# A change to a kernel

A Trainium2 kernel in raw Bass. Each change is traced through the code before it is run; then its result is given, and at the end why.

## The inputs

From the reference program:

~~~python
kernel_name = 'mk_decoder_postln_d4_seqx_r4_c4b520'
~~~

The reference program's inputs, by name, type and shape:

~~~text
x: float32 [8, 256, 256]
ctx_1024: float32 [8, 77, 256]
L0_attn_qkv_w: float32 [256, 768]
L0_attn_qkv_b: float32 [768]
L0_attn_w1_write: float32 [256, 64]
L0_attn_w2_write: float32 [256, 64]
L0_attn_w1_read: float32 [256, 64]
L0_attn_w2_read: float32 [256, 64]
L0_attn_kv_geo_w: float32 [256, 512]
L0_attn_out_w: float32 [256, 256]
L0_attn_out_b: float32 [256]
L0_attn_kv_gate: float32 []
L0_attn_mem_scale: float32 [16]
L0_attn_decay_logits: float32 [16]
L0_xattn_ln1_w: float32 [256]
L0_xattn_ln1_b: float32 [256]
L0_xattn_ln2_w: float32 [256]
L0_xattn_ln2_b: float32 [256]
L0_xattn_Wq: float32 [256, 1024]
L0_xattn_Wkv: float32 [256, 2048]
L0_xattn_Wo: float32 [1024, 256]
L0_ffn_router_w: float32 [256, 8]
L0_ffn_w1: float32 [8, 256, 256]
L0_ffn_w2: float32 [8, 256, 256]
L0_ffn_shared_gate_up: float32 [256, 512]
L0_ffn_shared_down: float32 [256, 256]
L0_ffn_shared_gate_w: float32 [256, 1]
L1_attn_Wq: float32 [256, 256]
L1_attn_bq: float32 [256]
L1_attn_Wk: float32 [256, 256]
L1_attn_bk: float32 [256]
L1_attn_Wv: float32 [256, 256]
L1_attn_bv: float32 [256]
L1_xattn_ln1_g: float32 [256]
L1_xattn_ln1_b: float32 [256]
L1_xattn_ln2_g: float32 [256]
L1_xattn_ln2_b: float32 [256]
L1_xattn_Wq: float32 [256, 1024]
L1_xattn_Wkv: float32 [256, 2048]
L1_xattn_Wo: float32 [1024, 256]
L1_ffn_expert_sel: float32 [16, 256]
L1_ffn_keys: float32 [16, 256, 64]
L1_ffn_values: float32 [16, 64, 256]
L1_ffn_route_scale: float32 [1]
L2_attn_Wq_w: float32 [256, 256]
L2_attn_Wq_b: float32 [256]
L2_attn_Wk_w: float32 [256, 256]
L2_attn_Wk_b: float32 [256]
L2_attn_Wv_w: float32 [256, 256]
L2_attn_Wv_b: float32 [256]
L2_attn_Wo_w: float32 [256, 256]
L2_attn_Wo_b: float32 [256]
L2_xattn_Wq: float32 [256, 256]
L2_xattn_bq: float32 [256]
L2_xattn_Wk: float32 [256, 256]
L2_xattn_bk: float32 [256]
L2_xattn_Wv: float32 [256, 256]
L2_xattn_bv: float32 [256]
L2_xattn_Wp: float32 [256, 256]
L2_xattn_bp: float32 [256]
L2_ffn_rhs: float32 [256, 256]
L3_attn_W_in: float32 [1024, 256]
L3_attn_b_in: float32 [1024]
L3_attn_W_gate: float32 [512, 256]
L3_attn_b_gate: float32 [512]
L3_attn_W_out: float32 [256, 512]
L3_attn_b_out: float32 [256]
L3_attn_A_log: float32 [512, 16]
L3_attn_B_mat: float32 [512, 16]
L3_attn_C_mat: float32 [512, 16]
L3_attn_D_vec: float32 [512]
L3_xattn_Wq: float32 [256, 256]
L3_xattn_bq: float32 [256]
L3_xattn_Wk: float32 [256, 256]
L3_xattn_bk: float32 [256]
L3_xattn_Wv: float32 [256, 256]
L3_xattn_bv: float32 [256]
L3_xattn_Wo: float32 [256, 256]
L3_xattn_bo: float32 [256]
L3_ffn_gate_w: float32 [256, 8]
L3_ffn_w1: float32 [8, 256, 1024]
L3_ffn_w2: float32 [8, 1024, 256]
~~~

## The kernel

This version passes the check below. Parts that the changes do not touch are left out, as marked.

~~~python
from collections import namedtuple
from contextlib import ExitStack
import numpy as np
import concourse.bass as bass
from concourse import mybir
F32 = mybir.dt.float32
BF16 = mybir.dt.bfloat16
I32 = mybir.dt.int32
U32 = mybir.dt.uint32
ALU = mybir.AluOpType
ACT = mybir.ActivationFunctionType
AX = mybir.AxisListType
P = 128
B = 8
# ... lines 15 to 25 left out
MASKED = -1e30
BANK = 512
# ... lines 28 to 52 left out
CONST = columns([("ident", 128), ("causal", 128), ("causal_t", 128), ("block", 128), ("tri", 128), ("ones", 128),
                 ("steps", 256), ("past", 256), ("iota", 16), ("neg_half", 16), ("half", 64), ("row", 1),
                 ("head", HT), ("line_head", H), ("even", 1), ("odd", 1), ("sel", 3 * H), ("count", P)])
# ... lines 56 to 77 left out
def part(image, table, name, chunks=None):
    at, n = table[name]
    v = image[:, at:at + n]
    return v.rearrange("p (c n) -> p c n", c=chunks) if chunks else v
def tail_dve(nc, S, dve, meanwhile=None):
# ... lines 83 to 99 left out
def pool_rstd(nc, S, pool):
# ... lines 101 to 104 left out
    nc.gpsimd.tensor_tensor(S.rstd[:], S.rstd[:], part(S.const, CONST, "neg_half")[:, 0:TT], ALU.pow)\
# ... lines 106 to 119 left out
def tail_act(nc, S, act, slot, b):
# ... lines 121 to 123 left out
    nc.scalar.activation(S.x_t[:, :, bass.ds(b * T, T)],
                         S.O[:, slot, :].rearrange("p (c t) -> p c t", c=C), ACT.Copy).then_inc(S.o_free[slot], 1)
def pool_residual(nc, S, pool, b, bias=None):
# ... lines 127 to 135 left out
def dve_output(nc, S, dve, slot, meanwhile=None):
# ... lines 137 to 152 left out
Marks = namedtuple("Marks", "setup pads v_sb v_full k_full k_sb k_dma q_full q_sb q_dma s_full max_done neg_full neg_sb "
                            "neg_dma st_full exp_done pv_full attn_ready y_full yn_ready yt_full xt_done ln_stat "
                            "rstd_ready xres_ready y_read c_in c_stat c_rstd cn_ready cnt_sb first_done x_done xa_done xd_done halves_sb sums_read xa_full "
# ... lines 156 to 161 left out
def settle(engine, mark, total):
    engine.wait_ge(mark, total)
    engine.sem_inc(mark, -total)
# ... lines 165 to 171 left out
def cross16(nc, S, k, scale, first):
    W, TB, M = S.arena[k % 2], PACK[k], S.marks
    used = sum(n for _, n in TB.values())
    NK = B * CTX
    with ExitStack() as ctx:
        def sb(name, shape, dt=F32):
            return ctx.enter_context(nc.sbuf_tensor(f"{name}_{k}", shape, dt))
# ... lines 179 to 185 left out
        rec = sb("rec", [P, C * T])
# ... lines 187 to 217 left out
        def _(pe):
# ... lines 219 to 276 left out
            def product(b, t):
# ... lines 278 to 291 left out
                if t == 1:
                    last.then_inc(M.pv_full, 1)
# ... lines 294 to 365 left out
        def _(act):
            bk_even, bk_odd = part(W, TB, "bk_even"), part(W, TB, "bk_odd")
            even, odd = part(S.const, CONST, "even"), part(S.const, CONST, "odd")
# ... lines 369 to 378 left out
            def maxima(b):
                act.wait_ge(M.neg_full, b + 1)
                nc.scalar.activation(neg_t[:], S_q[0:H, 0:T], ACT.Copy).then_inc(M.neg_sb, 1)
            def transposed(b):
                act.wait_ge(M.yt_full, b + 1)
                y = S_y if b < B - 1 else S_q
                nc.scalar.activation(S.x_t[:, :, b * T:(b + 1) * T], y.rearrange("p (c t) -> p c t", c=C), ACT.Copy)\
                    .then_inc(M.xt_done, 1)
            act.wait_ge(S.weights_ready[k], 16)
            for t in range(C):
                act.wait_ge(M.k_full, t + 1)
                nc.scalar.activation(k_nat[:, t, :], S.R[:, t, 0:NK], ACT.Identity, bias=bk_odd[:, t:t + 1], scale=odd).then_inc(M.k_sb, 1)
            act.wait_ge(M.setup, 1)
            queries(0)
            for t in range(C):
                nc.scalar.activation(k_pad[:, 2 * t, :], S.R[:, t, 0:NK], ACT.Identity, bias=bk_even[:, t:t + 1], scale=even)\
# ... lines 395 to 413 left out
        def _(dve):
# ... lines 415 to 421 left out
            def quotient(b):
                dve.wait_ge(M.pv_full, b + 1)
                nc.vector.reciprocal(rec[:], S_den)
                dve.drain()
                nc.vector.tensor_tensor(attn_t[:, b % 2, :, :].rearrange("p c t -> p (c t)"), S_num, rec[:], ALU.mult)\
# ... lines 427 to 481 left out
            settle(dve, M.pv_full, B)
# ... lines 483 to 486 left out
        def _(pool):
# ... lines 488 to 497 left out
            for b in range(B):
# ... lines 499 to 501 left out
                nc.gpsimd.tensor_tensor(rstd[:, b % 2, :], rstd[:, b % 2, :], part(S.const, CONST, "neg_half")[:, 0:TT], ALU.pow)\
# ... lines 503 to 506 left out
def causal16(nc, S, k, scale):
    W, TB, M = S.arena[k % 2], PACK[k], S.marks
    used = sum(n for _, n in TB.values())
    with ExitStack() as ctx:
        def sb(name, shape, dt=F32):
            return ctx.enter_context(nc.sbuf_tensor(f"{name}_{k}", shape, dt))
# ... lines 513 to 519 left out
        rec = sb("rec", [P, C * T])
# ... lines 521 to 558 left out
        def _(pe):
# ... lines 560 to 585 left out
            def scores(b, f):
# ... lines 587 to 604 left out
                for j in range(4):
                    last = nc.tensor.matmul(bank(j).rearrange("p (m n) -> p m n", m=m)[:, :, n - P:n], S.ident_b,
                                            causal.unsqueeze(1).to_broadcast([P, m, P]), start=False, stop=True,
# ... lines 608 to 618 left out
            def scores_t(b, f):
# ... lines 620 to 633 left out
                for j in range(4):
                    last = nc.tensor.matmul(bank(j).rearrange("p (m n) -> p m n", m=m)[:, :, 0:P], S.ident_b,
                                            causal_t.unsqueeze(1).to_broadcast([P, m, P]), start=False, stop=True,
                                            skip_group_check=True)
                last.then_inc(M.st_full, 1)
            def product(b, t, kt):
# ... lines 640 to 656 left out
                if kt == 1 and t == 1:
                    last.then_inc(M.pv_full, 1)
# ... lines 659 to 751 left out
        def _(act):
            bk_even, bk_odd = part(W, TB, "bk_even"), part(W, TB, "bk_odd")
            even, odd = part(S.const, CONST, "even"), part(S.const, CONST, "odd")
            def keys(b):
# ... lines 756 to 758 left out
                for t in range(C):
                    nc.scalar.activation(k_nat[:, t, :], S_q[:, t * T:(t + 1) * T], ACT.Identity, bias=bk_odd[:, t:t + 1], scale=odd)
                for t in range(C):
                    last = nc.scalar.activation(k_pad[:, b % 3, 2 * t, :], S_q[:, t * T:(t + 1) * T], ACT.Identity,
                                                bias=bk_even[:, t:t + 1], scale=even)
# ... lines 764 to 773 left out
            def maxima(b):
                act.wait_ge(M.neg_full, b + 1)
                nc.scalar.activation(neg_t[:], S_y[0:H, 0:T], ACT.Copy).then_inc(M.neg_sb, 1)
            def transposed(b):
                act.wait_ge(M.yt_full, b + 1)
                y = S_y if b < B - 1 else S_q
                nc.scalar.activation(S.x_t[:, :, b * T:(b + 1) * T], y.rearrange("p (c t) -> p c t", c=C), ACT.Copy)\
# ... lines 781 to 807 left out
        def _(dve):
# ... lines 809 to 825 left out
            def quotient(b):
                dve.wait_ge(M.pv_full, b + 1)
                nc.vector.reciprocal(rec[:], S_den)
                dve.drain()
                nc.vector.tensor_tensor(attn_t[:, b % 2, :, :].rearrange("p c t -> p (c t)"), S_num, rec[:], ALU.mult)\
# ... lines 831 to 874 left out
            settle(dve, M.pv_full, B)
# ... lines 876 to 879 left out
        def _(pool):
# ... lines 881 to 890 left out
            for b in range(B):
# ... lines 892 to 894 left out
                nc.gpsimd.tensor_tensor(rstd[:, b % 2, :], rstd[:, b % 2, :], part(S.const, CONST, "neg_half")[:, 0:TT], ALU.pow)\
# ... lines 896 to 899 left out
def block16(nc, S, k, scale):
    W, TB, M = S.arena[k % 2], PACK[k], S.marks
    used = sum(n for _, n in TB.values())
    with ExitStack() as ctx:
        def sb(name, shape, dt=F32):
            return ctx.enter_context(nc.sbuf_tensor(f"{name}_{k}", shape, dt))
# ... lines 906 to 912 left out
        rec = sb("rec", [P, 2, T])
# ... lines 914 to 942 left out
        def _(pe):
# ... lines 944 to 1009 left out
            def product(b):
# ... lines 1011 to 1032 left out
                last.then_inc(M.pv_full, 1)
# ... lines 1034 to 1098 left out
        def _(act):
            bk_even, bk_odd = part(W, TB, "bk_even"), part(W, TB, "bk_odd")
            even, odd = part(S.const, CONST, "even"), part(S.const, CONST, "odd")
            def keys(b):
# ... lines 1103 to 1105 left out
                for t in range(C):
                    nc.scalar.activation(k_nat[:, t, :], S_q[:, t * T:(t + 1) * T], ACT.Identity, bias=bk_odd[:, t:t + 1], scale=odd)
                for t in range(C):
                    last = nc.scalar.activation(k_pad[:, b % 3, 2 * t, :], S_q[:, t * T:(t + 1) * T], ACT.Identity,
                                                bias=bk_even[:, t:t + 1], scale=even)
# ... lines 1111 to 1121 left out
            def maxima(b):
                act.wait_ge(M.neg_full, b + 1)
                nc.scalar.activation(neg_t[:], S_y[0:H, 0:T], ACT.Copy).then_inc(M.neg_sb, 1)
            def transposed(b):
                act.wait_ge(M.yt_full, b + 1)
                nc.scalar.activation(S.x_t[:, :, b * T:(b + 1) * T], S_y.rearrange("p (c t) -> p c t", c=C), ACT.Copy)\
# ... lines 1128 to 1149 left out
        def _(dve):
# ... lines 1151 to 1167 left out
            def quotient(b):
                dve.wait_ge(M.pv_full, b + 1)
                nc.vector.reciprocal(rec[:], S.O[:, :, T:2 * T])
                dve.drain()
                for blk in range(2):
                    last = nc.vector.tensor_tensor(attn_t[:, b % 2, :, :].rearrange("p c (q e n) -> p (c q) e n", q=TT, e=2)[:, :, blk, :],
                                                   S.O[:, blk, 0:T].rearrange("p (g n) -> p g n", n=HB),
                                                   rec[:, blk, :].rearrange("p (g n) -> p g n", n=HB), ALU.mult)
# ... lines 1176 to 1213 left out
            settle(dve, M.pv_full, B)
# ... lines 1215 to 1217 left out
        def _(pool):
# ... lines 1219 to 1221 left out
            for b in range(B):
# ... lines 1223 to 1225 left out
                nc.gpsimd.tensor_tensor(S.rstd[:], S.rstd[:], part(S.const, CONST, "neg_half")[:, 0:TT], ALU.pow)\
# ... lines 1227 to 1230 left out
def geometry16(nc, S, k, scale):
    W, TB, M = S.arena[k % 2], PACK[k], S.marks
# ... lines 1233 to 1242 left out
    with ExitStack() as ctx:
        def sb(name, shape, dt=F32):
            return ctx.enter_context(nc.sbuf_tensor(f"{name}_{k}", shape, dt))
# ... lines 1246 to 1266 left out
        weigh = sb("weigh", [P, RT, H])
        lam = sb("lam", [P, H])
        lam_rows = sb("lam_rows", [P, RT])
        neg_max = sb("neg_max", [P, 2, TT, H])
        neg_t = sb("neg_t", [H, T])
        rec = sb("rec", [P, C * T])
        attn_t = sb("attn_t", [P, 2, C, T])
        xres = sb("xres_own", [P, 2, TT, D])
        ysb = sb("ysb_own", [P, 2, TT, D])
# ... lines 1276 to 1282 stand in the diff
            return S.R[:, j // 2, j % 2 * BANK:(j % 2 + 1) * BANK]
        def exps_of(kt, t, j, s):
            if kt == 0:
                return prob_t[:, t, j * BANK + s * T:j * BANK + (s + 1) * T]
            return prob_t[:, 2, j * BANK + (2 * t + s) * P:j * BANK + (2 * t + s + 1) * P]
        block = ctx.enter_context(nc.Block())
        @block.sync
        def _(sp):
            def keys(b):
                sp.wait_ge(M.k_sb, b + 1)
# ... lines 1293 to 1312 left out
        def _(pe):
# ... lines 1314 to 1402 left out
            def scores(b, f):
# ... lines 1404 to 1421 left out
                for j in range(4):
                    last = nc.tensor.matmul(bank(j).rearrange("p (m n) -> p m n", m=m)[:, :, n - P:n], S.ident_b,
                                            causal.unsqueeze(1).to_broadcast([P, m, P]), start=False, stop=True,
# ... lines 1425 to 1432 left out
            def scores_t(b, f):
# ... lines 1434 to 1447 left out
                for j in range(4):
                    last = nc.tensor.matmul(bank(j).rearrange("p (m n) -> p m n", m=m)[:, :, 0:P], S.ident_b,
                                            causal_t.unsqueeze(1).to_broadcast([P, m, P]), start=False, stop=True,
                                            skip_group_check=True)
                last.then_inc(M.st_full, 1)
            def product(b, t, kt):
                if kt == 0:
                    pe.wait_ge(M.exp_done, 3 * b + t + 1)
                    if t == 0:
                        pe.wait_ge(M.v_sb, b + 1)
                        if b >= 1:
                            pe.wait_ge(M.sums_read, b)
# ... lines 1460 to 1462 left out
                for s, sums in enumerate((S_one, S_two)):
                    for j in range(4):
                        last = nc.tensor.matmul(sums[32 * j:32 * j + 32, at], v2[:, b % 4, kt, 8 * t + 2 * j + s, :], exps_of(kt, t, j, s),
                                                start=(t == 0 and kt == 0), stop=(kt == 1), skip_group_check=True)
                if kt == 1 and t == 1:
                    last.then_inc(M.pv_full, 1)
# ... lines 1469 to 1555 left out
            settle(pe, M.sums_read, B)
# ... lines 1557 to 1562 left out
        def _(act):
            even, odd = part(S.const, CONST, "even"), part(S.const, CONST, "odd")
# ... lines 1565 to 1571 left out
            def line_parts(i, w, tt):
                if (i, f"l{'wr'[w]}{tt}") in line_at:
                    line_full()
                    nc.scalar.activation(lines[:, tt, w, :], S_q[:, 0:384], ACT.Copy).then_inc(M.qb_done, 1)
            def geometric(i, tt):
                if tt == 0 and (i, "ng0") in mixed_at:
                    mixed_full()
                    nc.scalar.activation(geo[:, 0, :, :].rearrange("p a n -> p (a n)"), S_y, ACT.Copy).then_inc(M.yb_done, 1)
                if tt == 1 and (i, "ng1") in line_at:
                    line_full()
                    nc.scalar.activation(geo[:, 1, :, :].rearrange("p a n -> p (a n)"), S_q, ACT.Copy).then_inc(M.qb_done, 1)
# ... lines 1583 to 1586 left out
            def keys(i):
                if (i, "kt") in mixed_at:
# ... lines 1589 to 1592 left out
                    for t in range(C):
                        nc.scalar.activation(k_nat[:, t, :], S_y[:, t * T:(t + 1) * T], ACT.Identity, bias=even, scale=odd)
                    for t in range(C):
                        last = nc.scalar.activation(k_pad[:, b % 3, 2 * t, :], S_y[:, t * T:(t + 1) * T], ACT.Identity, bias=odd, scale=even)
# ... lines 1597 to 1605 left out
                    act.drain().then_inc(M.q_sb, 1)
            def exps(b, f):
                act.wait_ge(M.st_full, 3 * b + f + 1)
                nc.scalar.activation(prob_t[:, f, :], S.R[:].rearrange("p a n -> p (a n)"), ACT.Exp).then_inc(M.exp_done, 1)
            def maxima(b):
                mixed_full()
                nc.scalar.activation(neg_t[:], S_y[0:H, 0:T], ACT.Copy).then_inc(M.yb_done, 1)
                act.drain().then_inc(M.neg_sb, 1)
            def halves(b):
# ... lines 1615 to 1622 stand in the diff
                nc.scalar.activation(S.x_t[:, :, b * T:(b + 1) * T], y.rearrange("p (c t) -> p c t", c=C), ACT.Copy)\
                    .then_inc(M.yb_done, 1)
            act.wait_ge(S.weights_ready[k], 16)
            nc.scalar.activation(lam[:], part(W, TB, "decay"), ACT.Exp, scale=-1.0)
            nc.scalar.activation(lam_rows[:], part(W, TB, "decay_rows"), ACT.Exp, scale=-1.0).then_inc(M.lam_exp, 1)
            act.wait_ge(M.setup, 1)
            for i in range(-AHEAD, B + 4):
                if 0 <= i - 1 < B:
                    maxima(i - 1)
# ... lines 1632 to 1642 left out
                if 0 <= i - 1 < B:
                    exps(i - 1, 1)
                keys(i)
                geometric(i, 0)
                queries(i)
                if 0 <= i - 1 < B:
                    exps(i - 1, 2)
                geometric(i, 1)
            settle(act, M.setup, 1)
# ... lines 1652 to 1662 stand in the diff
                    dve.wait_ge(M.qd_full, from_line[0])
                    nc.vector.tensor_tensor(kv[:, tt, :, :].rearrange("p a n -> p (a n)"), S_q, part(W, TB, "nat_b"), ALU.add).then_inc(M.qb_done, 1)
            def unit_lines(b):
                dve.wait_ge(M.qb_done, done(LINE_JOBS, line_at, "lr1", b))
                flat = prods.rearrange("p t w n -> p (t w) n")
                halves = lines.rearrange("p t w n -> p (t w) n")
                nc.vector.tensor_tensor(flat, halves[:, :, 0:192], halves[:, :, 192:384], ALU.mult)
                dve.drain()
                both = line.rearrange("p (a h) i -> p a (h i)", h=H)
                nc.vector.tensor_tensor(both, flat[:, :, 0:96], flat[:, :, 96:192], ALU.subtract)
# ... lines 1673 to 1679 left out
                nc.vector.reciprocal(norm2, norm2)
                dve.drain()
                nc.vector.tensor_tensor(unit, line, norm2.unsqueeze(2).to_broadcast([P, TT * 2 * H, 6]), ALU.mult).then_inc(M.line_ready, 1)
# ... lines 1683 to 1691 left out
            def gated(b):
# ... lines 1693 to 1695 left out
                nc.vector.reciprocal(gate, gate)
# ... lines 1697 to 1699 left out
                for tt in range(TT):
                    nc.vector.tensor_tensor(geo[:, tt, :, :].rearrange("p a (h d) -> p a h d", h=H),
                                            geo[:, tt, :, :].rearrange("p a (h d) -> p a h d", h=H),
                                            gate[:, tt, :].unsqueeze(1).unsqueeze(3).to_broadcast([P, 2, H, DH16]), ALU.mult)
# ... lines 1704 to 1707 left out
                            v2[:, b % 4, tt, s:H:2, 16 * s:16 * s + 16],
                            kv[:, tt, 1, :].rearrange("p (g m) -> p g m", m=32)[:, :, 16 * s:16 * s + 16],
                            geo[:, tt, 1, :].rearrange("p (g m) -> p g m", m=32)[:, :, 16 * s:16 * s + 16], ALU.add)
                last.then_inc(M.v_sb, 1)
                nc.vector.tensor_tensor(k_enh, kv[:, :, 0, :], geo[:, :, 0, :], ALU.add).then_inc(M.kg_ready, 1)
            def maxima(b, f):
                dve.wait_ge(M.s_full, 3 * b + f + 1)
                n = P if f == 0 else T
                neg = neg_max[:, b % 2, min(f, 1), :].rearrange("p (j c) -> p j c", j=4)
                nc.vector.tensor_reduce(neg if f == 0 else neg[:, :, 2 * f - 2:2 * f],
# ... lines 1718 to 1731 stand in the diff
                from_mixed[0] += 1
                dve.wait_ge(M.yd_full, from_mixed[0])
                dve.wait_ge(M.xres_ready, b + 1)
                y = S_y if b < B - 1 else S_q
                nc.vector.tensor_tensor(ysb[:, b % 2, :, :], y.rearrange("p (t d) -> p t d", t=TT), xres[:, b % 2, :, :], ALU.add)\
                    .then_inc(M.yb_done, 1)
                dve.drain()
                for tt in range(TT):
                    nc.vector.bn_stats(bst[:, b % 2, tt, :], ysb[:, b % 2, tt, :])
# ... lines 1741 to 1758 left out
            nc.vector.reciprocal(lam[:], lam[:])
            nc.vector.reciprocal(lam_rows[:], lam_rows[:])
# ... lines 1761 to 1763 left out
            nc.vector.tensor_tensor(weigh[:], part(S.const, CONST, "sel").rearrange("p (j h) -> p j h", j=RT),
                                    lam[:].unsqueeze(1).to_broadcast([P, RT, H]), ALU.mult)
# ... lines 1766 to 1780 left out
                if i + 2 < B:
                    unit_lines(i + 2)
                plain(i, 0)
                if 0 <= i < B:
                    maxima(i, 2)
                scanned(i, 0)
                plain(i, 1)
                scanned(i, 1)
                scanned(i, 2)
            settle(dve, M.lam_exp, 1)
# ... lines 1791 to 1796 stand in the diff
        @block.gpsimd
        def _(pool):
            bo = part(W, TB, "bo")
            def residual(b):
                for tt in range(TT):
                    last = nc.gpsimd.tensor_tensor(xres[:, b % 2, tt, :], S.x_nat[:, b * TT + tt, :], bo, ALU.add)
                last.then_inc(M.xres_ready, 1)
            def features(b):
                pool.wait_ge(M.line_ready, b + 1)
                out = feat.rearrange("p t w (h f) -> p (t w h) f", f=21)
# ... lines 1807 to 1818 left out
            for i in range(-AHEAD, B + 3):
                b = i - 3
                if 0 <= b < B:
# ... lines 1822 to 1824 left out
                    nc.gpsimd.tensor_tensor(rstd[:, b % 2, :], rstd[:, b % 2, :], part(S.const, CONST, "neg_half")[:, 0:TT], ALU.pow)\
# ... lines 1826 to 1835 left out
def perceiver(nc, S, k, contexts):
    W, TB, M = S.arena[k % 2], PACK[k], S.marks
# ... lines 1838 to 1860 left out
    with ExitStack() as ctx:
        def sb(name, shape, dt=F32):
            return ctx.enter_context(nc.sbuf_tensor(f"{name}_{k}", shape, dt))
# ... lines 1864 to 1881 left out
        rec = sb("rec", [P, 2, 2])
# ... lines 1883 to 2069 left out
        def _(act):
# ... lines 2071 to 2077 left out
            def job(name, b, bank, mark):
# ... lines 2079 to 2087 left out
                elif name[0] == "q":
                    last = nc.scalar.activation(q_t[b % 2][:, 2 * i:2 * i + 2, :].rearrange("p h t -> p (h t)"), bank, ACT.Copy, scale=XD ** -0.5)
                elif name[0] == "v":
                    kc, n, first = KC[i // 2]
                    last = nc.scalar.activation(v[b % 2][0:n, kc, i % 2 * BANK:(i % 2 + 1) * BANK], bank[0:n, :], ACT.Copy)
                elif name[0] == "w":
                    t, n = LC[i // 2]
                    last = nc.scalar.activation(ctx_v[t][0:n, i % 2 * BANK:(i % 2 + 1) * BANK], bank[0:n, :], ACT.Copy)
                elif name[0] == "c":
                    t, n = LC[i]
                    last = nc.scalar.activation(S.ctx_hat[:, :, t * P:t * P + n],
                                                bank[:, 0:2 * P].rearrange("p (c t) -> p c t", c=C)[:, :, 0:n], ACT.Copy)
                else:
                    last = nc.scalar.activation(S.x_t[:, :, b * T:(b + 1) * T], bank.rearrange("p (c t) -> p c t", c=C), ACT.Copy)
# ... lines 2102 to 2113 left out
            def evacuate(g):
                m, qt = g // TT, g % TT
                act.wait_ge(M.t_full, g + 1)
                nc.scalar.activation(prob_t[:, m % 2, 1, :, qt * P:(qt + 1) * P],
                                     S.T[:, 1, 0:3 * P].rearrange("p (c q) -> p c q", c=3), ACT.Copy).then_inc(M.pt_act, 1)
# ... lines 2119 to 2147 left out
        def _(dve):
# ... lines 2149 to 2178 left out
            def shares(g):
                dve.wait_ge(M.exp_done, g + 1)
                nc.vector.reciprocal(rec[:, g % 2, :], den[:, g % 2, :])
                dve.drain()
                nc.vector.tensor_tensor(prob[:, g % 2, :, :], prob[:, g % 2, :, :], rec[:, g % 2, :].unsqueeze(2).to_broadcast([P, 2, XK]), ALU.mult)\
# ... lines 2184 to 2231 left out
            for m in range(B * HP + 1):
# ... lines 2233 to 2238 left out
                if m < B * HP:
                    shares(2 * m)
                    shares(2 * m + 1)
# ... lines 2242 to 2268 left out
        def _(pool):
            neg_half = part(S.const, CONST, "neg_half")
# ... lines 2271 to 2310 left out
def act_logits(nc, S, act, logits_t):
    act.wait_ge(S.logits_full, 1)
    act.sem_inc(S.logits_full, -1)
    nc.scalar.activation(logits_t[:], S.T[:, 0, :], ACT.Copy).then_inc(S.logits_sb, 1)
# ... lines 2315 to 2318 left out
def dve_top(nc, S, dve, gate, prob, top, index, index_f, pick, n, experts):
# ... lines 2320 to 2329 left out
    for j in range(n):
        nc.vector.tensor_tensor(pick[:, :, j, :], part(S.const, CONST, "iota")[:, 0:experts].unsqueeze(1).to_broadcast(each),
# ... lines 2332 to 2344 left out
def moe_silu(nc, S, k):
# ... lines 2346 to 2360 left out
    with ExitStack() as ctx:
        def sb(name, shape, dt=F32):
            return ctx.enter_context(nc.sbuf_tensor(f"{name}_{k}", shape, dt))
# ... lines 2364 to 2437 left out
        def _(pe):
            gu, down = part(W, TB, "gate_up", C), part(W, TB, "down", FC)
            tri, ones = part(S.const, CONST, "tri"), part(S.const, CONST, "ones")
# ... lines 2441 to 2556 left out
            def turned(b):
# ... lines 2558 to 2576 left out
            turned(0)
            turned(1)
            residual(7)
            second_choices(3)
            for b in range(2, B):
                turned(b)
            pe.sem_inc(G.past_all, 1)
        @block.scalar
        def _(act):
# ... lines 2586 to 2596 left out
            def sh_out(b):
                act.wait_ge(G.sh_out_full, b + 1)
                for tt in range(TT):
                    last = nc.scalar.activation(scaled[:, b * TT + tt, :], S.T[:, 1, tt * D:(tt + 1) * D], ACT.Copy,
# ... lines 2601 to 2613 left out
            for i in range(NS + 1):
                if i < NS:
# ... lines 2616 to 2618 left out
                    nc.scalar.activation(xe_t[:, i % 2, :, :], S.T[:, 0, 0:C * P].rearrange("p (c n) -> p c n", c=C), ACT.Copy)\
# ... lines 2620 to 2630 left out
                if i < NT:
                    nc.scalar.activation(weight[:, i, :], S.ident, ACT.Copy, scale=top[:, i, 1:2]).then_inc(G.weights_made, 1)
# ... lines 2633 to 2641 left out
            def turned(b):
                act.wait_ge(G.xt_new, b + 1)
                nc.scalar.activation(S.x_t[:, :, b * T:(b + 1) * T], banks[b].rearrange("p (c t) -> p c t", c=C), ACT.Copy).then_inc(G.xt_done, 1)
            normed(0)
            for q in range(1, 4):
                turned(2 * q - 2)
                turned(2 * q - 1)
                normed(q)
            turned(B - 2)
            turned(B - 1)
            act.drain().then_inc(G.past_all, 1)
        @block.vector
        def _(dve):
            iota, steps = part(S.const, CONST, "iota"), part(S.const, CONST, "count")
# ... lines 2656 to 2659 left out
            nc.vector.tensor_scalar(row_from_1[:], part(S.const, CONST, "row"), 1.0, None, ALU.add)
# ... lines 2661 to 2668 left out
            nc.vector.tensor_tensor(in_fours(prob), logits[:, :, :, 0:E],
                                    total[:].rearrange("p (j i) -> p j i", j=4).unsqueeze(3).to_broadcast([P, 4, 4, E]), ALU.subtract).then_inc(S.o_free[0], 1)
# ... lines 2671 to 2676 left out
            nc.vector.reciprocal(total[:], total[:])
            nc.vector.reciprocal(shared_gate[:], shared_gate[:])
            dve.drain()
            nc.vector.tensor_tensor(prob[:], prob[:], total[:].unsqueeze(2).to_broadcast(each), ALU.mult)
# ... lines 2681 to 2689 left out
            for j in range(K2):
                nc.vector.tensor_tensor(pick[:, j, :, :], iota[:, 0:E].unsqueeze(1).to_broadcast(each),
# ... lines 2692 to 2713 left out
            nc.vector.tensor_tensor(above[:], until[:, :, J - 1:J].to_broadcast([P, E, J]), level[:].unsqueeze(1).to_broadcast([P, E, J]), ALU.is_gt)
# ... lines 2715 to 2717 left out
            nc.vector.tensor_tensor_scan(tile_end[:], part(S.const, CONST, "ones")[:, 0:E], tiles[:], 0.0, ALU.mult, ALU.add)
# ... lines 2719 to 2721 left out
            nc.vector.scalar_tensor_tensor(until[:], tile_start[:].unsqueeze(2).to_broadcast([P, E, J]), float(P), until[:], ALU.mult, ALU.add)
# ... lines 2723 to 2736 left out
            nc.vector.tensor_tensor(at_tile[:], steps[:, 0:NS].unsqueeze(1).to_broadcast([P, J, NS]),
                                    tile_of[:].unsqueeze(2).to_broadcast([P, J, NS]), ALU.is_equal)
            dve.drain()
            nc.vector.tensor_scalar(at_value[:, :, 0, :], at_tile[:], row_from_1[:], None, ALU.mult)
            nc.vector.tensor_tensor(at_value[:, :, 1, :], at_tile[:], order[:].unsqueeze(2).to_broadcast([P, J, NS]), ALU.mult)
            for i in range(4):
# ... lines 2743 to 2746 left out
                nc.vector.tensor_tensor(at_place[:, some, :], steps.unsqueeze(1).to_broadcast(shape),
                                        place[:, some].unsqueeze(2).to_broadcast(shape), ALU.is_equal)
# ... lines 2749 to 2762 left out
            nc.vector.tensor_tensor(behind[:], steps[:, 0:NS].unsqueeze(2).to_broadcast([P, NS, E]),
                                    tile_end[:].unsqueeze(1).to_broadcast([P, NS, E]), ALU.is_gt)
# ... lines 2765 to 2792 left out
            def sums(q):
# ... lines 2794 to 2810 left out
            for q in range(4):
                sums(q)
            dve.sem_inc(G.past_all, 1)
        @block.gpsimd
        def _(pool):
            neg_half = part(S.const, CONST, "neg_half")
# ... lines 2817 to 2840 left out
def moe_relu(nc, S, k):
    W, TB, M = S.arena[k % 2], PACK[k], S.marks
# ... lines 2843 to 2846 left out
    with ExitStack() as ctx:
        def sb(name, shape, dt=F32):
            return ctx.enter_context(nc.sbuf_tensor(f"{name}_{k}", shape, dt))
# ... lines 2850 to 2951 left out
        def _(act):
# ... lines 2953 to 2960 left out
            for j, bank in enumerate(banks):
                act.wait_ge(M.k_full, j + 1)
                nc.scalar.activation(gate_t[:, j * BANK:(j + 1) * BANK], bank[0:64, :], ACT.Copy).then_inc(M.k_sb, 1)
            settle(act, M.k_full, len(banks))
            def spread(b, half):
# ... lines 2966 to 2968 left out
                nc.scalar.activation(gates[:, half, :, :], S.T[:], ACT.Copy).then_inc(M.kg_ready, 1)
            def transposed(b):
                act.wait_ge(M.yt_full, b + 1)
                nc.scalar.activation(S.x_t[:, :, b * T:(b + 1) * T], S.O[:, 1, :].rearrange("p (c t) -> p c t", c=C), ACT.Copy)\
# ... lines 2973 to 2982 left out
        def _(dve):
# ... lines 2984 to 3023 left out
            nc.vector.reciprocal(prob[:], prob[:])
# ... lines 3025 to 3035 left out
            nc.vector.tensor_tensor(pick[:], part(S.const, CONST, "iota")[:, 0:E].unsqueeze(1).unsqueeze(1).to_broadcast(four),
                                    index_f[:, :, 0:CHOSEN].unsqueeze(3).to_broadcast(four), ALU.is_equal)
            nc.vector.reciprocal(total[:], total[:])
# ... lines 3039 to 3042 left out
            nc.vector.tensor_tensor(prob[:], prob[:], total[:].unsqueeze(2).to_broadcast(each), ALU.mult)
# ... lines 3044 to 3072 left out
        def _(pool):
            for b in range(B):
# ... lines 3075 to 3077 left out
                nc.gpsimd.tensor_tensor(rstd[:, b % 2, :], rstd[:, b % 2, :], part(S.const, CONST, "neg_half")[:, 0:TT], ALU.pow)\
                    .then_inc(M.rstd_ready, 1)
            settle(pool, M.ln_stat, B)
def int8_product(nc, S, k):
    W, TB, M = S.arena[k % 2], PACK[k], S.marks
    with ExitStack() as ctx:
        def sb(name, shape, dt=F32):
            return ctx.enter_context(nc.sbuf_tensor(f"{name}_{k}", shape, dt))
# ... lines 3086 to 3156 left out
        def _(act):
# ... lines 3158 to 3163 left out
            def transposed(b):
                act.wait_ge(M.yt_full, b + 1)
                nc.scalar.activation(S.x_t[:, :, b * T:(b + 1) * T], S.R[:, b % 2, 0:BANK].rearrange("p (c t) -> p c t", c=C), ACT.Copy)\
# ... lines 3167 to 3169 left out
            nc.scalar.activation(rhs_q[:].rearrange("p c n -> p (c n)"), S.O[:, 0, :], ACT.Copy).then_inc(M.k_sb, 1)
# ... lines 3171 to 3178 left out
        def _(dve):
# ... lines 3180 to 3207 left out
            def columns_quantised():
# ... lines 3209 to 3214 left out
                nc.vector.reciprocal(col_inv[:], col_scale[:])
# ... lines 3216 to 3224 left out
            for i in range(B + 3):
# ... lines 3226 to 3236 left out
                if i < B:
                    nc.vector.reciprocal(row_inv[:], row_scale[:, i % 4, :])
# ... lines 3239 to 3255 left out
        def _(pool):
            for b in range(B):
# ... lines 3258 to 3260 left out
                nc.gpsimd.tensor_tensor(rstd[:, b % 2, :], rstd[:, b % 2, :], part(S.const, CONST, "neg_half")[:, 0:TT], ALU.pow)\
                    .then_inc(M.rstd_ready, 1)
            settle(pool, M.ln_stat, B)
def selective_scan(nc, S, k):
    W, TB, M = S.arena[k % 2], PACK[k], S.marks
# ... lines 3266 to 3270 left out
    with ExitStack() as ctx:
        def sb(name, shape, dt=F32):
            return ctx.enter_context(nc.sbuf_tensor(f"{name}_{k}", shape, dt))
# ... lines 3274 to 3280 left out
        odd = sb("odd", [P, BANK])
# ... lines 3282 to 3297 left out
        def sums(i, a):
# ... lines 3299 to 3304 left out
        def _(pe):
# ... lines 3306 to 3323 left out
            def skipped(i):
# ... lines 3325 to 3327 left out
                nc.tensor.matmul(sums(i, 0), skip[:, i % CT, :], xp[:, i % 2, :], start=True, stop=False, skip_group_check=True)
            def summed(i, n):
# ... lines 3330 to 3333 left out
                for a in range(2):
                    for h in range(2):
                        rows, to = slice(h * HB, (h + 1) * HB), (h + a) % 2 * HB
                        last = nc.tensor.matmul(sums(i, a)[to:to + HB, :], diag[rows, i % CT, n + a, :], state[rows, (q + a) % HELD, :],
                                                start=(a == 1 and n == 0), stop=False, skip_group_check=True)
                last.then_inc(M.state_used, 2)
            def swapped(i):
                pe.wait_ge(M.odd_sb, i + 1)
                nc.tensor.matmul(sums(i, 0), swap[:], odd[:], start=False, stop=True, skip_group_check=True).then_inc(M.pv_full, 1)
            def output(i):
                g, ct = i // CT, i % CT
                if ct == 0:
                    if g >= 1:
                        pe.wait_ge(M.xt_done, PAIR * g)
                    for s in range(PAIR):
                        for tt in range(TT):
                            nc.tensor.matmul(S.O[:, s, tt * D:(tt + 1) * D], part(S.const, CONST, "ones")[0:1, :],
# ... lines 3351 to 3411 left out
        def _(act):
# ... lines 3413 to 3432 left out
            def odd_part(i):
                act.wait_ge(M.odd_full, i + 1)
                nc.scalar.activation(odd[:], sums(i, 1), ACT.Copy).then_inc(M.odd_sb, 1)
            def transposed(b):
                act.wait_ge(M.yt_full, b + 1)
                nc.scalar.activation(S.x_t[:, :, b * T:(b + 1) * T], S.O[:, b % PAIR, :].rearrange("p (c t) -> p c t", c=C), ACT.Copy)\
# ... lines 3439 to 3442 left out
            nc.scalar.activation(neg_a[:], neg_a[:], ACT.Copy, scale=-1.0)
# ... lines 3444 to 3478 left out
        def _(dve):
# ... lines 3480 to 3490 left out
            def product(i):
                dve.wait_ge(M.pv_full, i + 1)
                dve.wait_ge(M.g_done, i + 1)
                nc.vector.scalar_tensor_tensor(gated[:, i % 3, :], gated[:, i % 3, :], 1.0, sums(i, 0), ALU.add, ALU.mult)\
# ... lines 3495 to 3522 left out
            nc.vector.tensor_tensor(diag[:, 0, :, :], halves[:].unsqueeze(1).to_broadcast([P, NS, HB]),
                                    bc[:, 0, :].unsqueeze(2).to_broadcast([P, NS, HB]), ALU.mult).then_inc(M.setup, 1)
# ... lines 3525 to 3548 left out
            settle(dve, M.pv_full, UNITS)
# ... lines 3550 to 3552 left out
        def _(pool):
            for b in range(B):
# ... lines 3555 to 3557 left out
                nc.gpsimd.tensor_tensor(S.rstd[:], S.rstd[:], part(S.const, CONST, "neg_half")[:, 0:TT], ALU.pow)\
                    .then_inc(M.rstd_ready, 1)
            settle(pool, M.ln_stat, B)
def moe_capacity(nc, S, k, out):
    W, TB, M = S.arena[k % 2], PACK[k], S.marks
# ... lines 3563 to 3570 left out
    with ExitStack() as ctx:
        def sb(name, shape, dt=F32):
            return ctx.enter_context(nc.sbuf_tensor(f"{name}_{k}", shape, dt))
# ... lines 3574 to 3634 left out
        def _(pe):
            gate = part(W, TB, "gate", C)
            tri, ones = part(S.const, CONST, "tri"), part(S.const, CONST, "ones")
# ... lines 3638 to 3750 left out
        def _(act):
# ... lines 3752 to 3755 left out
            def transposes():
                for c in range(C):
                    act.wait_ge(S.at_full, 1)
                    act.sem_inc(S.at_full, -1)
                    nc.scalar.activation(xe_t[:, c, :], S.T[:, c, 0:CAP], ACT.Copy).then_inc(S.t_free[c], 1)
            transposes()
            for e in range(E3):
# ... lines 3763 to 3779 left out
                for h in range(2):
                    third = S.O[:, 1, 0:P] if e < E3 - 1 else S.T[:, 0, 0:P]
                    last = nc.scalar.activation(ye[0:HB, s, 2, h * P:(h + 1) * P], third[h * HB:(h + 1) * HB, :], ACT.Copy)
# ... lines 3783 to 3785 left out
        def _(dve):
            iota = part(S.const, CONST, "iota")
# ... lines 3788 to 3794 left out
            nc.vector.tensor_scalar(token[:], token[:], part(S.const, CONST, "row"), 1.0, ALU.add, ALU.add)
# ... lines 3796 to 3800 left out
            nc.vector.tensor_tensor(in_fours(prob), logits,
                                    total[:].rearrange("p (j i) -> p j i", j=4).unsqueeze(3).to_broadcast([P, 4, 4, E3]), ALU.subtract).then_inc(S.o_free[0], 1)
            dve.drain().then_inc(S.max_ready, 1)
            nc.vector.scalar_tensor_tensor(one_hot[:], prob[:], 0.0, down[:].unsqueeze(1).to_broadcast(each), ALU.is_ge, ALU.mult)
# ... lines 3805 to 3807 left out
            nc.vector.tensor_tensor(one_hot[:], down[:].unsqueeze(1).to_broadcast(each), from_end[:].unsqueeze(2).to_broadcast(each),
# ... lines 3809 to 3813 left out
            nc.vector.reciprocal(total[:], total[:])
# ... lines 3815 to 3836 left out
            nc.vector.tensor_tensor(of_part[:], iota[:, 0:3].unsqueeze(1).to_broadcast([P, NT, 3]),
                                    part_of[:].unsqueeze(2).to_broadcast([P, NT, 3]), ALU.is_equal)
            dve.drain()
            nc.vector.tensor_tensor(parts[:], of_part[:], token[:].unsqueeze(2).to_broadcast([P, NT, 3]), ALU.mult)
            dve.drain()
            nc.vector.tensor_tensor(at_tile[:], one_hot[:].unsqueeze(3).to_broadcast([P, NT, E3, 3]),
                                    parts[:].unsqueeze(2).to_broadcast([P, NT, E3, 3]), ALU.mult)
            for half in range(2):
                tiles, some = slice(half * NT // 2, (half + 1) * NT // 2), [P, NT // 2, P]
                nc.vector.tensor_tensor(at_place[:, tiles, :], part(S.const, CONST, "count").unsqueeze(1).to_broadcast(some),
                                        place[:, tiles].unsqueeze(2).to_broadcast(some), ALU.is_equal)
                dve.drain().then_inc(S.h_ready, 1)
            nc.vector.tensor_tensor(of_part[:], of_part[:], total[:].unsqueeze(2).to_broadcast([P, NT, 3]), ALU.mult)
            dve.drain()
            nc.vector.tensor_tensor(gate_at[:], one_hot[:].unsqueeze(3).to_broadcast([P, NT, E3, 3]),
                                    of_part[:].unsqueeze(2).to_broadcast([P, NT, E3, 3]), ALU.mult).then_inc(S.h_ready, 1)
# ... lines 3853 to 3918 left out
            def weighed(t, n, sums):
                nc.vector.scalar_tensor_tensor(ye[0:n, s, t, :], sums, gate_of[0:n, 3 * e + t:3 * e + t + 1],
# ... lines 3921 to 3944 left out
        def _(pool):
            neg_half = part(S.const, CONST, "neg_half")
# ... lines 3947 to 3986 left out
def decoder(nc, dram, layers=range(12)):
    with ExitStack() as ctx:
        S = Shared()
        def sb(name, shape, dt=F32):
            return ctx.enter_context(nc.sbuf_tensor(name, shape, dt))
# ... lines 3992 to 3995 left out
        S.max_ready = sem("max_ready")
        S.p_ready = sem("p_ready")
        S.o_full = sem("o_full")
        S.q_full = sem("q_full")
        S.logits_full = sem("logits_full")
        S.logits_sb = sem("logits_sb")
        S.v_full = sem("v_full")
        S.v_full_act = sem("v_full_act")
        S.h_full = sem("h_full")
        S.h_full_up = sem("h_full_up")
        S.y_full = sem("y_full")
        S.at_full = sem("at_full")
        S.yt_full = sem("yt_full")
        S.ln_stat = sem("ln_stat")
        S.ln_rstd = sem("ln_rstd")
        S.yn_ready_pe = sem("yn_ready_pe")
        S.yn_ready_pool = sem("yn_ready_pool")
        S.yn_free = sem("yn_free")
        S.x_ready = sem("x_ready")
        S.xres_ready = sem("xres_ready")
        S.xres_free = sem("xres_free")
        S.xc_ready = sem("xc_ready")
        S.xc_free = sem("xc_free")
        S.setup_act = sem("setup_act")
        S.setup_dve = sem("setup_dve")
        S.hid_free = sem("hid_free")
        S.h_ready = sem("h_ready")
        S.sg_ready = sem("sg_ready")
        S.sh_ready = sem("sh_ready")
        S.to_ready = sem("to_ready")
        S.scattered = sem("scattered")
        S.ye_free = sem("ye_free")
        S.ye_ready = sem("ye_ready")
        S.out_stored = sem("out_stored")
        S.r_free = sems("r_free")
        S.t_free = sems("t_free")
        S.o_free = sems("o_free")
        S.ew_ready = sems("ew_ready")
        S.ew_free = sems("ew_free")
        S.fetched = sems("fetched", 4)
        S.sent = sems("sent")
        S.rows_fetched = sems("rows_fetched", 8)
        S.rows_sent = sems("rows_sent", 6)
        S.xe_free = sems("xe_free")
        S.weights_ready = sems("weights_ready", len(PACK))
        S.marks = Marks(*[sem(f"a_{name}") for name in Marks._fields])
        loaded = ctx.enter_context(nc.semaphore("loaded"))
        set_up = ctx.enter_context(nc.semaphore("set_up"))
        S.x_nat = sb("x_nat", [P, B * TT, D])
        S.x_pad = sb("x_t", [P, C, N + 1])
        S.x_t = S.x_pad[:, :, 0:N]
        S.ctx_t = sb("ctx_t", [P, C, B * CTX])
        S.ctx_hat = sb("ctx_hat", [P, C, B * CTX])
        S.const = sb("const", [P, sum(n for _, n in CONST.values())])
        S.masks = sb("masks", [P, 3, P], BF16)
        ident_b = sb("ident_b", [P, P], BF16)
        S.arena = [sb(f"arena{i}", [P, W_COLS]) for i in range(2)]
        S.xc = sb("xc", [P, C, 1 + T])
        S.xres = sb("xres", [P, TT, D])
        S.ysb = sb("ysb", [P, TT, D])
        S.yn = sb("yn", [P, TT, D])
        S.bst = sb("bst", [P, TT, 6])
        S.mv = sb("mv", [P, TT, 2])
        S.rstd = sb("rstd", [P, TT])
        S.ident = part(S.const, CONST, "ident")
        S.ident_b = ident_b[:]
        S.R = ctx.enter_context(nc.psum_tensor("R", [P, 2, 2 * BANK], F32))
        S.T = ctx.enter_context(nc.psum_tensor("T", [P, 2, BANK], F32))
        S.O = ctx.enter_context(nc.psum_tensor("O", [P, 2, BANK], F32))
        S.packs = [dram[f"pack{i}"] for i in range(len(PACK))]
        S.ctx_dram, S.w1_dram, S.w2_dram = dram["ctx"], dram["w1"], dram["w2"]
        S.xe_dram = nc.dram_tensor("slots_in", (E3 * CAP + N, D), F32, kind="Internal").ap()
        S.v_dram = nc.dram_tensor("context_values", (B * CTX, XI), F32, kind="Internal").ap()
        S.planes = nc.dram_tensor("planes", (2 * N, D), F32, kind="Internal").ap()
        with nc.Block() as block:
            @block.sync
            def _(sp):
                sp.dma_start(S.x_t[:], dram["x_t"].rearrange("(c p) n -> p c n", p=P)).then_inc(loaded, 16)
                sp.dma_start(S.const[:], dram["const"]).then_inc(loaded, 16)
# ... lines 4075 to 4087 left out
            def _(dve):
                nc.vector.memset(S.x_pad[:, :, N:N + 1], 0.0)
                dve.wait_ge(loaded, 32)
                nc.vector.tensor_copy(S.masks[:, 0, :], part(S.const, CONST, "causal"))
                nc.vector.tensor_copy(S.masks[:, 1, :], part(S.const, CONST, "block"))
                nc.vector.tensor_copy(S.masks[:, 2, :], part(S.const, CONST, "causal_t"))
# ... lines 4094 to 4117 left out
def pack_inputs(i):
# ... lines 4119 to 4131 left out
    even = np.arange(P)[:, None] // DH16 % 2 == 0
    def mha(wq, bq, wk, bk, wv, bv, wo=None, bo=None):
        none = np.zeros((D, D), f)
        return [mat(wq), mat(wk), mat(wv), mat(none if wo is None else wo), cols(bq), cols(bk), rep(bv),
                rep(np.zeros(D, f) if bo is None else bo),
                np.where(even, cols(bk), 1.0), np.where(even, 1.0, cols(bk))]
# ... lines 4138 to 4187 left out
    const = cat(np.eye(P), np.where(j <= p, 0, MASKED), np.where(p <= j, 0, MASKED), np.where(p // 64 == j // 64, 0, MASKED),
                (p <= j) * 1.0, np.ones((P, P)), np.maximum(steps, 0), (steps > 0) * 1.0, rep(np.arange(16)),
                np.full((P, 16), -0.5), np.full((P, 64), 0.5), p * 1.0,
                (p // DH16 == np.arange(HT)) * 1.0, (p // LW == np.arange(H)) * 1.0, even * 1.0, ~even * 1.0, sel, rep(np.arange(P) + 1))
    arrays = {f"pack{n}": cat(*parts) for n, parts in enumerate(packs)}
    arrays |= {"x": x, "x_t": x.T, "ctx": c, "ctx_t": c.T, "const": const,
# ... lines 4194 to 4206 left out
~~~

## The check

Each version is built for the chip and then run in the instruction-level simulator with its race detector on. The run must end, and the outputs must be finite and agree with the reference within bounds. A version can fail by a data race, a semaphore race, a deadlock, NaN or inf, wrong values, a read of memory that it has not written, or a refusal by the build. The simulator fills memory that was never written with NaN and refuses most reads of bytes that still belong to an earlier tile.

## Change 1, to the kernel above

~~~diff
--- before.py
+++ after.py
@@ -1276,7 +1276,9 @@
         bst = sb("bst_own", [P, 2, TT, 6])
         mv = sb("mv_own", [P, 2, TT, 2])
         rstd = sb("rstd_own", [P, 2, TT])
-        own = sb("own", [P, 2, BANK])
+        own = sb("own", [P, BANK])
+        turned = sb("turned", [P, 2, BANK])
+        inverse = sb("inverse", [P, 16, 2])
         bq_s = sb("bq_s", [P, C])
         S_q, S_y, S_one, S_two = S.T[:, 0, :], S.T[:, 1, :], S.O[:, 0, :], S.O[:, 1, :]
         def bank(j):
@@ -1615,8 +1617,7 @@
                 act.wait_ge(M.pv_full, b + 1)
                 if b >= 1:
                     act.wait_ge(M.sums_read, b)
-                nc.scalar.activation(own[:, 0, :], S_one, ACT.Copy, scale=even)
-                nc.scalar.activation(own[:, 1, :], S_one, ACT.Copy, scale=odd).then_inc(M.halves_sb, 1)
+                nc.scalar.activation(own[:], S_one, ACT.Copy, scale=even).then_inc(M.halves_sb, 1)
             def transposed(b):
                 mixed_full()
                 y = S_y if b < B - 1 else S_q
@@ -1652,11 +1653,10 @@
             settle(act, M.qa_full, from_line[0])
             settle(act, M.ya_full, from_mixed[0])
             settle(act, M.st_full, 3 * B)
-            settle(act, M.pv_full, B)
         @block.vector
         def _(dve):
             from_mixed, from_line = [0], [0]
-            even, odd = part(S.const, CONST, "even"), part(S.const, CONST, "odd")
+            odd = part(S.const, CONST, "odd")
             def plain(i, tt):
                 if (i, f"nk{tt}") in line_at:
                     from_line[0] += 1
@@ -1718,14 +1718,17 @@
                                         S.R[:].rearrange("p a (e c n) -> p (a e) c n", e=2, n=n), AX.X, ALU.max, negate=True)\
                     .then_inc(M.max_done, 1)
             def quotient(b):
+                dve.wait_ge(M.pv_full, b + 1)
+                nc.vector.transpose(turned[:, 1, :], S_two)
                 dve.wait_ge(M.halves_sb, b + 1)
+                nc.vector.transpose(turned[:, 0, :], S_one)
                 shares = attn_t[:, b % 2, :, :].rearrange("p c t -> p (c t)")
-                nc.vector.scalar_tensor_tensor(rec[:], S_two, even, own[:, 1, :], ALU.mult, ALU.add)
-                nc.vector.scalar_tensor_tensor(shares, S_two, odd, own[:, 0, :], ALU.mult, ALU.add).then_inc(M.sums_read, 1)
-                dve.drain()
-                nc.vector.stream_shuffle(rec[:], rec[:], [(m + 16) % 32 for m in range(32)])
-                dve.drain()
-                nc.vector.reciprocal(rec[:], rec[:])
+                nc.vector.scalar_tensor_tensor(shares, S_two, odd, own[:], ALU.mult, ALU.add).then_inc(M.sums_read, 1)
+                sums = turned[:].rearrange("p s n -> p (s n)")[:, 16:2 * BANK - 16].rearrange("p (s n) -> p s n", s=2)[:, :, 0:BANK - 31:32]
+                dve.drain()
+                nc.vector.reciprocal(inverse[:].rearrange("p n s -> p s n"), sums)
+                dve.drain()
+                nc.vector.transpose(rec[:].rearrange("p (n s m) -> p n s m", s=2, m=16), inverse[:].unsqueeze(3).to_broadcast([P, 16, 2, 16]))
                 dve.drain()
                 nc.vector.tensor_tensor(shares, shares, rec[:], ALU.mult).then_inc(M.attn_ready, 1)
             def residual(b):
@@ -1791,6 +1794,7 @@
             settle(dve, M.qd_full, from_line[0])
             settle(dve, M.yd_full, from_mixed[0])
             settle(dve, M.s_full, 3 * B)
+            settle(dve, M.pv_full, B)
             settle(dve, M.halves_sb, B)
             settle(dve, M.xres_ready, B)
             settle(dve, M.rstd_ready, B)
~~~

### Trace

**Step 1. The hunks in order.**
- Allocations: `own` goes from [P, 2, BANK] to [P, BANK]. New are `turned` [P, 2, BANK] and `inverse` [P, 16, 2].
- ACT `halves`: one activation of `S_one` (bank 0 of O) scaled by `even` into `own[:]`; it carries the `halves_sb` increment. The odd half is dropped.
- ACT tail: `settle(act, M.pv_full, B)` is removed.
- DVE head: the name `even` is dropped.
- DVE `quotient`: a wait on `pv_full`, transposes of both O banks into `turned`, one combining op, a reciprocal on strided sums, a transpose from a broadcast of `inverse` into `rec`, and the product.
- DVE tail: `settle(dve, M.pv_full, B)` is added.

**Step 2. What do O's banks hold?** PE writes `sums[32 * j:32 * j + 32, at]` for j = 0..3 with `S_one` as s = 0 and `S_two` as s = 1. The old code took `rec` as `S_two*even + S_one*odd`, then moved it by 16 partitions. So within each 32-row group, `S_one` has values on rows 0..15 and denominators on rows 16..31, and `S_two` the reverse. The v2 write `16 * s:16 * s + 16` agrees. The numerators `S_two*odd + S_one*even` are unchanged in the new code: `own[:]` is `S_one*even`.

**Step 3. Does the slice of `turned` pick denominators?** The VectorE transpose works in independent 32x32 blocks, so turned[32a+i, s, 32n+j] = S_s[32a+j, 32n+i]. For s = 0 a denominator sits at j = 16, for s = 1 at j = 0. Flat, `turned` has 1024 columns. `[:, 16:2 * BANK - 16]` is 16:1008, which is 992 columns; split by s = 2 it is 496 each, starting at 16 and at 16 + 496 = 512. `[:, :, 0:BANK - 31:32]` is 0:481:32, which is 0, 32, ..., 480: 16 entries, all below 496. First trip s = 0: columns 16, 48, ..., 496. For s = 1: 512, 544, ..., 992, which is j = 0 of bank 1. Every picked element is a denominator.

**Step 4. Does the way back land on the right rows?** The reciprocal writes `inverse` seen as [P, 2, 16], matching the shape of `sums`, so inverse[32a+i, n, s] is the reciprocal for group a, head s, column 32n+i. The broadcast to [P, 16, 2, 16] streams 512 elements; block n has column 16s+m equal to inverse[.., n, s]. Transposed, rec[32a+16s+m, 32n+i] = inverse[32a+i, n, s].
- Rows 0..15 (s = 0) hold values of `S_one` and receive its denominator.
- Rows 16..31 receive that of `S_two`.
- Samples: n = 0, n = 7 (columns 224..255) and n = 15 (480..511) all stay in their own block.

The old shuffle's result is reproduced, and `rec` (C*T = 512) is fully written.

**Step 5. Are the operands legal?** The first two transposes read PSUM and write SBUF in fp32; the PSUM notes allow VectorE reads of any dtype at an element-aligned address. Both dims (128, 512) divide by 32. The combining op has one PSUM tensor, `S_two`, one SBUF tensor, `own`, and a pointer scalar, so the two-PSUM-input limit is not met. The last transpose takes a step-0 source of four dims with an innermost run of 16. The Trainium skill does not say whether the transpose accepts such a pattern. An operand carries up to four dims, and out and in have equal shapes [P, 16, 2, 16]. This remains a residual risk rather than a shown fault.

**Step 6. Are the DVE read-after-writes fenced?** The VectorE page warns that the pipeline flush does not make same-engine read-after-write safe.
- `turned` is written by both transposes; `dve.drain()` stands before the reciprocal reads it.
- `inverse` is written by the reciprocal; a drain precedes its transpose.
- `rec` and `shares`: a drain precedes the final `tensor_tensor`.

On the next trip `turned[:, 1, :]` is overwritten after the previous reciprocal, which two drains follow. `inverse` and `rec` are rewritten only after further drains in the next trip. No gap is found.

**Step 7. Can two engines meet in one O bank?** ACT reads bank 0 in `halves(b)`. DVE meanwhile reads bank 1, which is a different bank. DVE reads bank 0 only after `dve.wait_ge(M.halves_sb, b + 1)`, an increment carried by that ACT instruction itself. PE's last matmul of the group carries `pv_full`, and matmuls complete in order, so both banks are finished at b + 1. For refilling, PE waits `pe.wait_ge(M.sums_read, b)`. The `sums_read` increment sits on the combining op, issued after both transposes on the strict FIFO, so PE's wait for it covers them too; the old code likewise had an earlier `S_two` read before its carrier. At b = 0 no refill wait is needed; at b = 4, PE needs 4; at b = 7 it needs 7.

**Step 8. Is a single `own` buffer safe?** ACT writes at b after `act.wait_ge(M.sums_read, b)`, and the op that incremented to b is the one that read `own` at b - 1. For b = 0 there is no earlier reader. Closed by that wait.

**Step 9. Semaphore `pv_full` with two waiters.** ACT waits for 1..8 in `halves`, DVE for 1..8 in `quotient`, and DVE clears 8. Could the clear run before ACT's wait for 8? `quotient(7)` waits `halves_sb` >= 8; ACT raises it only after passing its own wait for 8. Every PE increment has arrived by then, because the settle waits for B. The clear is ordered after both waiters, and it comes before the next use of the mark only through the end of the block, as other settles do here. The `halves_sb` settle total stays B, one increment per trip.

**Step 10. Deadlock.** The added DVE wait on `pv_full` was already implied, since `halves_sb` b + 1 follows `pv_full` b + 1. No new edge closes a cycle.

**Step 11. Names and space.** ACT keeps `even` and `odd`. On DVE, no printed line after the change uses `even`; unseen DVE lines cannot be checked. Per partition, `own` loses 2048 B, `turned` takes 4096 B and `inverse` 128 B, a net of +2176 B; the total cannot be formed from the printed lines.

**Step 12. Forecast.** The arithmetic, fences and counts hold. The riskiest new access is the DVE read of `S_one`, closed by `dve.wait_ge(M.halves_sb, b + 1)`. What stays open is the builder's acceptance of the broadcast four-dim transpose, and the space. A pass is forecast, with a build refusal next.

Verdict before the run: it passes the check (chance of passing: 82 in 100).

### Result

The version passed the check. It also gave the right result on a Trainium2 chip.

## Why change 1 passed

A near version failed with a data race:

~~~text
RaceCondition: Single-core race (core 0)
READ(turned_0) without proper synchronization with prior op WRITE(turned_0) which is DVE instruction #112, but this READ is only synchronized with DVE instructions through #110.
Prior Instruction I-2448 : DVE StreamTranspose wait:S[a_pv_full]>=1 out=[dt.float32@turned_0_set+512:[[1024, 128], [1, 512]]] in=[dt.float32@O_set+512:[[1024, 128], [1, 512]]] 
Current Instruction I-2452 : DVE Reciprocal out=[dt.float32@inverse_0_set:[[32, 128], [1, 2], [2, 16]]] in=[dt.float32@turned_0_set+16:[[1024, 128], [496, 2], [32, 16]]] 
~~~

From that version to this one:

~~~diff
--- before.py
+++ after.py
@@ -1657,5 +1657,5 @@
         def _(dve):
             from_mixed, from_line = [0], [0]
-            even, odd = part(S.const, CONST, "even"), part(S.const, CONST, "odd")
+            odd = part(S.const, CONST, "odd")
             def plain(i, tt):
                 if (i, f"nk{tt}") in line_at:
@@ -1726,4 +1726,5 @@
                 nc.vector.scalar_tensor_tensor(shares, S_two, odd, own[:], ALU.mult, ALU.add).then_inc(M.sums_read, 1)
                 sums = turned[:].rearrange("p s n -> p (s n)")[:, 16:2 * BANK - 16].rearrange("p (s n) -> p s n", s=2)[:, :, 0:BANK - 31:32]
+                dve.drain()
                 nc.vector.reciprocal(inverse[:].rearrange("p n s -> p s n"), sums)
                 dve.drain()
~~~

The weak place is the new hand-over inside VectorE. `nc.vector.transpose(turned[:, 1, :], S_two)` and its twin for `S_one` write `turned`, and `nc.vector.reciprocal(inverse[:].rearrange("p n s -> p s n"), sums)` reads it strided. No wait on a semaphore raised by the transposes stands between them; only the `dve.drain()` after the `sums = ...` line orders them.

The near version lacks that drain. Its message pairs the write of I-2448, the StreamTranspose to `turned_0_set+512`, with the read of I-2452, the reciprocal of `turned_0_set+16`, "only synchronized with DVE instructions through #110" while the write is #112. The combining op issued between them did not count as synchronization for the checker.

The rule is on the VectorE skill page: the pipeline flush does not make a same-engine read-after-write safe. The message applies it. Whether the chip would misread without the drain is not run.

The rest holds too. Columns 16, 48, ..., 496 of bank 0 and 512, 544, ..., 992 flat are the denominators. The broadcast transpose returns each inverse to its rows. `halves_sb` keeps VectorE out of `S_one` until ScalarE has read it.

The trace in hindsight. Step 6 decided it: "`dve.drain()` stands before the reciprocal reads it" is the drain whose absence the near version's message reports. The recount agrees: 992 columns split as 496 and 496, 16 entries up to index 480, starts 16 and 512 (the message shows +16, step 496 by 2, step 32 by 16), and net growth 4096 + 128 - 2048 = 2176 bytes. The pass settles the doubts of steps 5 and 11: the builder takes the broadcast source in a transpose, and the buffers fit. Correct output on the chip supports that transpose there too. Steps 5, 11 and 12 left those points open rather than guessing.

To carry over. When a change adds a VectorE intermediate that the next VectorE op reads, look for a drain or semaphore wait between the last writer and the reader; an unrelated op in between did not satisfy the race detector here.
